# A change to a kernel

A Trainium2 kernel in raw Bass. Each change is traced through the code before it is run; then its result is given, and at the end why.

## The inputs

From the reference program:

~~~python
kernel_name = 'mk_early_fusion_embed_d1_tok_img768_r4_804004'
~~~

The reference program's inputs, by name, type and shape:

~~~text
x: float32 [64, 3, 64, 64]
x_txt: int32 [64, 77]
mask_BS_i1_0: int32 [64, 77]
pos_BS: int32 [64, 77]
mask_BS_i0_1: int32 [64, 77]
itok_BS_0_3: int32 [64, 77]
itok_BS_0_9: int32 [64, 77]
L0_tok_W: float32 [192, 768]
L0_tok_b: float32 [192]
L0_txt_W_word: float32 [30522, 192]
L0_txt_W_type: float32 [2, 192]
L0_txt_W_pos: float32 [128, 192]
L0_txt_W_match_ent: float32 [2, 192]
L0_txt_W_sf_ent: float32 [4, 192]
L0_txt_W_match_tok: float32 [2, 192]
L0_txt_W_sf_tok: float32 [4, 192]
L0_txt_W_etype: float32 [10, 192]
L0_txt_W_atype_ent: float32 [2, 192]
L0_txt_W_amatch: float32 [4, 192]
L0_txt_ln_gamma: float32 [192]
L0_txt_ln_beta: float32 [192]
L0_attn_w_qkv: float32 [192, 768]
L0_attn_temp: float32 [12, 1]
L0_attn_w_out: float32 [768, 192]
L0_attn_b_out: float32 [192]
L0_ffn_P: float32 [8, 192, 16]
L0_ffn_C: float32 [8, 64, 16]
L0_ffn_W1: float32 [8, 64, 16, 32]
L0_ffn_b1: float32 [8, 64, 32]
L0_ffn_W2: float32 [8, 64, 32, 16]
L0_ffn_b2: float32 [8, 64, 16]
L0_ffn_G1: float32 [128, 64]
L0_ffn_g1b: float32 [64]
L0_ffn_G2: float32 [64, 192]
L0_ffn_g2b: float32 [192]
~~~

## The kernel

This version passes the check below. Parts that the changes do not touch are left out, as marked.

~~~python
from contextlib import ExitStack
import numpy as np
import concourse.bass as bass
from concourse import mybir
from concourse.alu_op_type import AluOpType as ALU
ACT = mybir.ActivationFunctionType
AX = mybir.AxisListType
F32 = mybir.dt.float32
BF16 = mybir.dt.bfloat16
I32 = mybir.dt.int32
B = 64
NI, NT = 16, 77
N = NI + NT
TOK = B * N
# ... lines 15 to 25 left out
UT = UB * N
ST = 124
SUB = UT // ST
UNITS = B // UB
S, R, M, H, G = 8, 16, 64, 32, 64
E = S * M
TN = 496
TILES = TOK // TN
TSUB = TN // ST
EB, KH = M // 16, H // 8
PAIRS = S // 2
BLOCKS = 2 * EB
QUADS = BLOCKS * PAIRS
ZP = [0, 0, 0, 1, 1, 2]
WP = [0, 1, 2, 0, 1, 0]
ZROWS = 6 * R + 3
SENTINEL = -3.0e38
LATE = 28200
ARENA = 38840
# ... lines 45 to 77 stand in the diff
    return SLOT_OF[x] % RING
def bank_user_before(tile, x):
    at = SLOT_OF[x] - RING
    while True:
        if at < 0:
            at, tile = at + len(SLOTS), tile - 1
        user = SLOTS[at]
# ... lines 85 to 92 stand in the diff
            return ctx.enter_context(nc.semaphore(name))
        def sb(name, shape, dt=F32):
            return ctx.enter_context(nc.sbuf_tensor(name, shape, dt))
        h0 = nc.dram_tensor("h0_scratch", (TOK, D), F32, kind="Internal").ap()
        h1d = nc.dram_tensor("h1_scratch", (TOK, D), F32, kind="Internal").ap()
        zq = nc.dram_tensor("z_parts", (3, S * R, TOK), BF16, kind="Internal").ap()
        bq = nc.dram_tensor("bias_codes", (S * R, TOK), F32, kind="Internal").ap()
        gq = nc.dram_tensor("gates", (E, TOK), F32, kind="Internal").ap()
        ident = sb("ident", [128, 128])
        w1s = sb("w1_stack", [ZROWS, E * H], BF16)
        w2p = sb("w2_pad", [128, S * 16, 32])
        b2p = sb("b2_pad", [128, PAIRS, 32])
        g1w = sb("g1w", [128, G])
        g1b = sb("g1b", [G, 1])
        g2w = sb("g2w", [G + 1, D])
        arena = sb("arena", [128, ARENA])
        class Carver:
            def __init__(self, start=0, end=ARENA):
                self.at, self.end = start, end
            def __call__(self, rows, shape, dt=F32):
                words = int(np.prod(shape)) * (2 if dt == BF16 else 4)
                words = -(-words // 4)
                ap = arena[0:rows, self.at:self.at + words]
                self.at += words
                assert self.at <= self.end, self.at
# ... lines 118 to 125 left out
        code_bank = ctx.enter_context(nc.psum_tensor("code", [128, 512], F32))
        pair0, pair1 = ring[:, 0:2], ring[:, 2:4]
        banks = [ring[:, 4], ring[:, 5], ring[:, 6], code_bank]
        c1 = Carver(0, LATE)
        xt = c1(128, [KC, B * NI])
        cr = Carver(c1.at - KC * B * NI, c1.at + 512)
# ... lines 132 to 134 left out
        w2f = cr(128, [EB, S, KH * R])
# ... lines 136 to 163 left out
        b1f = c1(32, [EB, 128])
        b2f = c1(128, [PAIRS, R])
# ... lines 166 to 180 left out
        attended_end = c2.at
# ... lines 182 to 210 left out
        h1 = c2(ST, [SUB, D])
        zf = c2(128, [UT])
        zr = c2(128, [UT])
        zh = c2(128, [3, UT], BF16)
        sc = c2(ST, [SUB, S, M + 8])
        v8 = c2(ST, [SUB, S, 8])
        v4 = c2(ST, [SUB, S, 8])
        mr = c2(ST, [SUB, S, M + 8])
        sd = c2(ST, [SUB, E])
        se = c2(ST, [SUB, E])
        gu = c2(ST, [SUB, E])
        gs = c2(ST, [SUB, S])
        gr = c2(ST, [SUB, S])
        gg = c2(ST, [SUB, E])
        ct = Carver(LATE, LATE + 3 * 1024 + 3 * 256)
        gh = ct(128, [4, UT])
        bt = ct(128, [UT])
        c3 = Carver()
        gst = c3(128, [2, PAIRS, TN])
# ... lines 230 to 237 stand in the diff
        h1t = c3(ST, [TSUB, D])
        outt = c3(ST, [2, TSUB, D])
        s_w = sem("weights_loaded")
        s_w1f, s_w2f, s_b2f = sem("w1_raw_loaded"), sem("w2_raw_loaded"), sem("b2_raw_loaded")
        s_const = sem("pool_constants")
        s_cstd = sem("dve_constants")
        s_zero = sem("constants_zeroed")
        s_wc, s_ws = sem("w1_cast_to_part"), sem("w1_rest_taken")
        s_bc = sem("b2_placed")
        s_w2c = sem("w2_placed")
        s_stack = sem("w1_stack_written")
        s_xt = sem("patches_loaded")
        s_tl = sem("text_tables_loaded")
        s_ix = sem("word_ids_loaded")
        s_tneg, s_xm = sem("means_negated"), sem("mean_taken_off")
        s_word = [sem("words_gathered0"), sem("words_gathered1")]
        s_oh, s_tps, s_emb, s_tst = sem("onehots_made"), sem("table_rows_summed"), sem("emb_summed"), sem("text_stats")
        s_tmv, s_tve, s_trs, s_tn = sem("text_moments"), sem("text_var_eps"), sem("text_rstd"), sem("text_normed")
        s_tmul, s_to = sem("text_scaled"), sem("text_ready")
# ... lines 257 to 271 left out
        s_wv, s_wsq = sem("w_copied"), sem("w_squared")
        s_nm, s_inv, s_L = sem("norms_floored"), sem("norms_inverted"), sem("head_weights")
        s_lg, s_lt, s_lm, s_pe = sem("logits"), sem("logits_tempered"), sem("logits_max"), sem("logits_exp")
        s_pr, s_pi, s_ps, s_pse, s_pix = (sem("pi_recip"), sem("pi_made"), sem("pi_sum"), sem("pi_sum_eps"),
                                          sem("pi_complete"))
        s_pb = sem("pi_spread")
        s_wpi, s_rsc = sem("w_pi"), sem("pi_scale_copied")
        s_w2pi = sem("w2_pi")
        s_dt, s_ds, s_dm, s_na = sem("dots_summed"), sem("dots_scaled"), sem("dots_negated"), sem("neg_attn")
        s_o, s_hp, s_h1, s_h1d = sem("attended"), sem("out_product"), sem("h1_ready"), sem("h1_stored")
        s_z, s_zf, s_z1, s_zr, s_z2, s_z3, s_zd = (sem("z_product"), sem("z_copied"), sem("z_part1"), sem("z_rest"),
                                                   sem("z_part2"), sem("z_part3"), sem("z_stored"))
        s_sp, s_sc, s_v8, s_v4, s_mr = (sem("scores"), sem("scores_copied"), sem("top8"), sem("top4"),
                                        sem("chosen_marked"))
        s_sd, s_se, s_gu, s_gs, s_gr, s_gg = (sem("scores_shifted"), sem("scores_exp"), sem("gates_raw"),
                                              sem("gates_summed"), sem("gates_recip"), sem("gates_ready"))
        s_gt, s_gc, s_gd = sem("gates_transposed"), sem("gates_copied"), sem("gates_stored")
        s_gl = [sem(f"gates_loaded{q}") for q in range(2)]
        s_zl = [sem(f"codes_loaded{q}") for q in range(2)]
# ... lines 291 to 297 stand in the diff
            held = [(sm, v if isinstance(v, int) else eng.to_reg(v)) for sm, v in waits]
            if any(not isinstance(v, int) for _, v in held):
                eng.wait_ge(s_const, 1)
            for sm, v in held:
                wait(eng, sm, v)
        def duo_banks(duo):
            low = bank_of((duo, 0))
            assert duo not in WRAPS
            return ring[:, low:low + 2, 0:TN]
        def duo_bank(duo, k):
            return ring[:, bank_of((duo, k)), 0:TN]
        def gt_bank(s):
            return (banks[0], banks[1], pair1[:, 1])[s]
        def chunk(s, hb, k):
            return (s * KH + k) * EB + hb
        h0_b = h0.rearrange("(b n) d -> b n d", b=B)
        h0_u = h0.rearrange("(u s p) d -> u p s d", s=SUB, p=ST)
        h1_u = h1d.rearrange("(u s p) d -> u p s d", s=SUB, p=ST)
        h1_t = h1d.rearrange("(u s p) d -> u p s d", s=TSUB, p=ST)
        out_t = t["out"].rearrange("b n d -> (b n) d").rearrange("(u s p) d -> u p s d", s=TSUB, p=ST)
        gq_w = gq.rearrange("(q e) t -> e q t", e=128)
        gq_r = gq.rearrange("(j o m) t -> o m j t", j=PAIRS, o=2)
        zq_r = zq.rearrange("p (j o r) t -> p o r j t", j=PAIRS, o=2)
        def units_first(ap, e):
            return ap.rearrange("p (e k m h) -> p e k h m", e=EB, k=KH, m=16)[:, e]
        def stacked(ap, e):
            return ap.rearrange("p (k h e m) -> p e k h m", e=EB, k=KH, m=16)[:, e]
        s_wnow = sem("word_indices_placed")
        s_bp, s_bt, s_bd, s_bl = (sem("bias_product"), sem("bias_copied"), sem("bias_stored"),
                                  sem("bias_loaded"))
        s_cb = sem("bias_added")
# ... lines 329 to 344 left out
        block = ctx.enter_context(nc.Block())
        @block.sync
        def _(sp):
# ... lines 348 to 350 left out
            sp.dma_start(pos_ids, t["pos_ids"][0:1, :].to_broadcast([128, B * NT])).then_inc(s_tl, 16)
            sp.dma_start(wpos, t["w_pos"]).then_inc(s_tl, 16)
            sp.dma_start(wsmall, t["w_small"]).then_inc(s_tl, 16)
            sp.dma_start(tgam, t["gamma"][0:1, :].to_broadcast([TT, D])).then_inc(s_tl, 16)
            sp.dma_start(tbet, t["beta"][0:1, :].to_broadcast([TT, D])).then_inc(s_tl, 16)
# ... lines 356 to 358 left out
            for s in range(S):
                sp.dma_start(b1f[KH * s:KH * s + KH],
                             t["b1"][16 * s:16 * s + 16].rearrange("(e k) x -> k e x", e=EB)).then_inc(s_w1f, 16)
# ... lines 362 to 369 left out
            sp.dma_start(bout, t["b_out"][0:1, :].to_broadcast([ST, D])).then_inc(s_w2l, 16)
# ... lines 371 to 386 left out
            w2_from = t["w2"].rearrange("(m g a) (s e x) -> a e g m s x", m=16, a=2, s=S, e=EB)
            for a in range(2):
                for e in range(EB):
                    for g in range(EB):
                        rows = slice(64 * a + 16 * e, 64 * a + 16 * e + 16)
                        sp.dma_start(w2f[rows, g], w2_from[a, e, g]).then_inc(s_w2f, 16)
            with sp.Fori(0, 4) as pr:
# ... lines 394 to 429 left out
            for i in range(6):
                sp.dma_start(w1s[R * i:R * i + R].rearrange("r (s x) -> r s x", s=S),
                             w1h[:, WP[i]]).then_inc(s_stack, 16)
            for p in range(3):
                sp.dma_start(w1s[6 * R + p:6 * R + p + 1], b1h[:, p]).then_inc(s_stack, 16)
            for i in range(4):
                pass_sp(i)
            with sp.Fori(4, UNITS - 1) as i:
# ... lines 438 to 440 left out
            def load_codes(tile, half):
                for i in range(6):
                    sp.dma_start(zst[R * i:R * i + R, half],
                                 zq_r[ZP[i], half, :, :, bass.ds(tile * TN, TN)]).then_inc(s_zl[half], 16)
            def load_gates(tile, o):
                for h in range(2):
                    sp.dma_start(gst[64 * h:64 * h + 64, o],
                                 gq_r[o, :, :, bass.ds(tile * TN, TN)]).then_inc(s_gl[o], 16)
# ... lines 449 to 458 left out
            def load_bias(tile):
                wait_apart(sp, (s_cb, tile))
                sp.dma_start(bias_t, bq[:, bass.ds(tile * TN, TN)]).then_inc(s_bl, 16)
# ... lines 462 to 471 left out
            def refill(tile, o):
                wait_apart(sp, (s_hp1, DUOS * (tile - 1) + DUOS // 2 * (o + 1)))
                load_codes(tile, o)
                last = DUOS // 2 * (o + 1) - 1
                wait_apart(sp, (s_gat, dve_gated(tile - 1, last)), (s_pg, pool_gated(tile - 1, last)))
# ... lines 477 to 479 left out
            with sp.Fori(0, (TILES - 2) // 2) as i:
# ... lines 481 to 487 left out
            load_bias(TILES - 1)
            store_out(TILES - 2, 0)
            load_h1(TILES - 1)
            store_out(TILES - 1, 1)
            for par in range(2):
                wait_apart(sp, (s_od[par], 16 * (TILES // 2 + 1)))
        @block.gpsimd
        def _(pool):
            p_ = nc.gpsimd
            p_.iota(iota_i, pattern=[[0, 1]], base=0, channel_multiplier=1).then_inc(s_const, 1)
            p_.memset(ones_row, 1.0)
            p_.memset(mhalf, -0.5).then_inc(s_const, 1)
            def gather(jj, par):
                wait_apart(pool, (s_emb, jj - 1))
                p_.tensor_copy(wnow[:, par], widx[:, bass.ds(4 * jj, 4)]).then_inc(s_wnow, 1)
                wait_apart(pool, (s_wnow, jj + 1))
                for bb in range(4):
                    p_.indirect_dma_start(
                        word[:, par, bb], None, t["w_word"],
                        bass.IndirectOffsetOnAxis(ap=wnow[:, par, bb:bb + 1], axis=0)).then_inc(s_word[par], 16)
            def text_rstd(jj):
                wait_apart(pool, (s_tmv, jj + 1))
                p_.tensor_scalar_add(tve, tmv[:, :, 1], EPS_TXT).then_inc(s_tve, 1)
                pool.wait_ge(s_tve, jj + 1)
                p_.tensor_tensor(trs, tve, mhalf, ALU.pow).then_inc(s_trs, 1)
# ... lines 513 to 516 left out
            p_.affine_select(out=ident[:], in_=ident[:], compare_op=ALU.not_equal, fill=1.0, base=0,
# ... lines 518 to 520 left out
            p_.affine_select(out=maskh, in_=maskh, compare_op=ALU.is_ge, fill=0.0, base=0,
                             pattern=[[128, CH], [-64, HEADS]], channel_multiplier=1).then_inc(s_c2, 1)
            pool.wait_ge(s_c2, 1)
            p_.affine_select(out=maskh, in_=maskh, compare_op=ALU.is_ge, fill=0.0, base=63,
# ... lines 525 to 527 left out
            for b in range(UB):
                v = headsel[:, b].rearrange("p c (o d) -> p c o d", o=2)
                p_.affine_select(out=v, in_=v, compare_op=ALU.not_equal, fill=1.0, base=-32 * b,
# ... lines 531 to 533 left out
            with pool.Fori(0, 3) as pr:
# ... lines 535 to 541 left out
            p_.memset(lsel, 0.0)
            p_.memset(mh2, -0.5).then_inc(s_c2, 1)
            pool.wait_ge(s_c2, 7)
            def rstd(k, u, eps):
                wait_apart(pool, (s_mv[k], u + 1), (s_xn[k], u))
                p_.tensor_scalar_add(ve[k], mv[k][:, :, 1], eps).then_inc(s_ve[k], 1)
                pool.wait_ge(s_ve[k], u + 1)
                p_.tensor_tensor(rs[k], ve[k], mh2, ALU.pow).then_inc(s_rs[k], 1)
            def z_rest(u):
                pool.wait_ge(s_z1, u + 1)
                p_.tensor_tensor(zr, zf, zh[:, 0], ALU.subtract).then_inc(s_zr, 1)
            def z_part3(u):
                pool.wait_ge(s_z2, u + 1)
                p_.tensor_tensor(zh[:, 2], zr, zh[:, 1], ALU.subtract).then_inc(s_z3, 1)
            def shift(u, s):
                pool.wait_ge(s_v8, SUB * u + s + 1)
                wait(pool, s_se, SUB * u)
                p_.tensor_tensor(sd[:, s].rearrange("p (a b) -> p a b", a=S), sc[:, s, :, 0:M],
                                 v8[:, s, :, 0:1].to_broadcast([ST, S, M]), ALU.subtract).then_inc(s_sd, 1)
            def gates(u, s):
                pool.wait_ge(s_gr, SUB * u + s + 1)
                wait(pool, s_gt, SUB * u)
                p_.tensor_tensor(gg[:, s].rearrange("p (a b) -> p a b", a=S),
                                 gu[:, s].rearrange("p (a b) -> p a b", a=S),
                                 gr[:, s].unsqueeze(2).to_broadcast([ST, S, M]), ALU.mult).then_inc(s_gg, 1)
            def w2_pi(u, c):
                pool.wait_ge(s_wpi, CH * u + c + 1)
                p_.tensor_tensor(w2pi[:, c], wpi[:, c], wv[:, c], ALU.mult).then_inc(s_w2pi, 1)
            def attended(u, c):
# ... lines 571 to 574 left out
                p_.tensor_tensor(o, o, natt[:, c].unsqueeze(2).to_broadcast([128, UB, N]), ALU.mult).then_inc(s_o, 1)
            def residual_biased(u):
                pool.wait_ge(s_xr, 16 * (u + 1))
                wait(pool, s_h1, u)
                p_.tensor_tensor(xb, xr, bout.unsqueeze(1).to_broadcast([ST, SUB, D]), ALU.add).then_inc(s_xb, 1)
# ... lines 580 to 600 left out
                    z_part3(g)
                    gates(g, 0)
                    shift(g, 2)
                if has(b):
                    residual_biased(b)
                if has(g):
                    gates(g, 1)
                    gates(g, 2)
                if has(a + 1):
                    rstd("A", a + 1, EPS_LN)
            pool.wait_ge(s_w2l, 16 * (6 + UB + S))
            rstd("A", 0, EPS_LN)
            for i in range(4):
                pass_pool(i)
            with pool.Fori(4, UNITS - 1) as i:
                pass_pool(i)
            for i in range(UNITS - 1, UNITS + 2):
                pass_pool(i)
            stage2_over(pool)
# ... lines 620 to 648 stand in the diff
            def image(k):
                act.wait_ge(s_ips, k + 1)
                wait(act, s_idma[k % 2], 16 * (k // 2))
                a_.copy(img[:, k % 2], banks[k % 2][:, 0:D]).then_inc(s_iev, 1)
                act.wait_ge(s_iev, k + 1)
                act.dma_start(h0_b[8 * k:8 * k + 8, 0:NI, :], img[:, k % 2]).then_inc(s_idma[k % 2], 16)
            def mean_off(jj):
                act.wait_ge(s_tneg, jj + 1)
                wait(act, s_tmul, jj - 1)
                for bb in range(4):
                    last = a_.activation(tnorm[:, jj % 2, bb], emb[:, jj % 2, D * bb:D * bb + D], ACT.Identity,
                                         bias=tneg[:, bb:bb + 1])
                last.then_inc(s_xm, 1)
            def b2_placed():
                for o in range(2):
                    rows = slice(64 * o, 64 * o + 64)
                    last = a_.copy(b2p[rows, :, 16 * o:16 * o + 16], b2f[rows])
                last.then_inc(s_bc, 1)
            for jj in range(JJ):
# ... lines 668 to 674 left out
                if jj == 7:
                    act.wait_ge(s_w1f, 16 * (S + 1))
                    for e in range(EB):
                        a_.copy(stacked(w1h[:, 0], e), units_first(w1f, e))
                    a_.copy(b1h[:, 0].rearrange("p (h x) -> p h x", h=8),
# ... lines 680 to 683 left out
                if jj == 8:
                    act.wait_ge(s_w2f, 16 * 2 * EB * EB)
                    w2v = w2f.rearrange("p g (j o) (k r) -> p g o j k r", o=2, r=R)
                    w2o = w2p[:].rearrange("p (j o k g) c -> p g o j k c", j=PAIRS, o=2, k=KH)
                    for g in range(EB):
                        for o in range(2):
                            last = a_.copy(w2o[:, g, o, :, :, 16 * o:16 * o + 16], w2v[:, g, o])
                    last.then_inc(s_w2c, 1)
                if jj == 9:
                    act.wait_ge(s_ws, 1)
                    a_.copy(w1h[:, 1], w1r)
                    a_.copy(b1h[:, 1], b1r).then_inc(s_wc, 1)
            stage1_over(act)
            def xT(k, u):
                act.wait_ge(s_tp[k], u + 1)
                a_.copy(xt0[k], banks[0][:, 0:UT])
                a_.copy(xt1[k], banks[1][0:D1, 0:UT]).then_inc(s_xt_[k], 1)
            def w_copy(u, c):
# ... lines 702 to 704 left out
                a_.copy(wv[:, c], src).then_inc(s_wv, 1)
                for b in range(UB):
                    last = a_.activation(wsq[:, c, N * b:N * b + N], src[:, N * b:N * b + N], ACT.Square,
                                         accum_out=n2[:, c, b:b + 1])
                last.then_inc(s_wsq, 1)
            def copy_bias(u):
                act.wait_ge(s_bp, u + 1)
                wait(act, s_bd, 16 * u)
                a_.copy(bt, pair1[:, 0, 0:UT]).then_inc(s_bt, 1)
            def z_copies(u):
# ... lines 715 to 717 left out
                a_.copy(zf, pair1[:, 1, 0:UT]).then_inc(s_zf, 1)
                a_.copy(zh[:, 0], pair1[:, 1, 0:UT]).then_inc(s_z1, 1)
            def z_part2(u):
                act.wait_ge(s_zr, u + 1)
                a_.copy(zh[:, 1], zr).then_inc(s_z2, 1)
            def scores_copy(u, s):
# ... lines 724 to 726 left out
                a_.copy(sc[:, s, :, 0:M], banks[2][0:ST, :].rearrange("p (a b) -> p a b", a=S)).then_inc(s_sc, 1)
            def logits_exp(u):
                act.wait_ge(s_lm, u + 1)
                a_.activation(pe_, lg, ACT.Exp, bias=nmax, accum_out=psm).then_inc(s_pe, 1)
            def scores_exp(u, s):
                act.wait_ge(s_sd, SUB * u + s + 1)
                wait(act, s_gu, SUB * u)
                a_.activation(se[:, s], sd[:, s], ACT.Exp).then_inc(s_se, 1)
            def gates_copy(u, s):
# ... lines 736 to 739 left out
                a_.copy(gh[:, :, ST * s:ST * s + ST],
# ... lines 741 to 774 left out
            with act.Fori(4, UNITS) as i:
                pass_act(i)
            for i in range(UNITS, UNITS + 2):
                pass_act(i)
            copy_bias(UNITS - 1)
            stage2_over(act)
            act.wait_ge(s_ones, 2)
            act.wait_ge(s_w, 64)
            def gelu(tile, duo):
                act.wait_ge(s_hp1, DUOS * tile + duo + 1)
                to_pool = hid[:, POOL_DUOS.index(duo) % 2] if duo in POOL_DUOS else None
                if duo in POOL_DUOS:
                    wait(act, s_pg, pool_gated(tile, duo) - 2)
                if duo in WRAPS:
                    for k in range(2):
                        product = duo_bank(duo, k)
                        last = a_.activation(product if to_pool is None else to_pool[:, k], product,
                                             ACT.Gelu_apprx_tanh)
                    last.then_inc(s_hid, 1)
                else:
# ... lines 795 to 803 stand in the diff
                              bias=g1b[:]).then_inc(s_y1, 1)
            def tile_act(tile, first):
# ... lines 806 to 819 stand in the diff
            v_ = nc.vector
            v_.memset(ident[:], 0.0)
            v_.memset(tempc, 0.0)
            v_.memset(cbd, 0.0)
            v_.memset(maskh, 1.0)
            v_.memset(headsel, 0.0)
            v_.memset(b2p[:], 0.0)
            v_.memset(w2p[:], 0.0).then_inc(s_zero, 1)
            dve.wait_ge(s_const, 1)
            v_.tensor_copy(iota_f, iota_i).then_inc(s_cstd, 1)
            dve.wait_ge(s_tl, 16 * 7)
            v_.tensor_scalar(small_ids[0:2], small_ids[0:2], 0, None, ALU.is_gt).then_inc(s_cstd, 1)
            dve.wait_ge(s_cstd, 2)
            def onehots(jj, par):
                wait(dve, s_tps, jj - 1)
                v_.tensor_scalar(ohp[:, par].rearrange("p a b -> p (a b)"), pos_ids[:, bass.ds(jj * 448, 448)],
                                 iota_f, None, ALU.is_equal)
                v_.tensor_scalar(ohs[:, par].rearrange("p a b -> p (a b)"), small_ids[:, bass.ds(jj * 448, 448)],
                                 rowidx, None, ALU.is_equal).then_inc(s_oh, 1)
            def scaled(jj, par):
                dve.wait_ge(s_xm, jj + 1)
                dve.wait_ge(s_trs, jj + 1)
                for bb in range(4):
                    last = v_.scalar_tensor_tensor(out=tmul[:, bb], in0=tnorm[:, par, bb], scalar=trs[:, bb:bb + 1],
                                                   in1=tgam, op0=ALU.mult, op1=ALU.mult)
                last.then_inc(s_tmul, 1)
            def shifted(jj, par):
                dve.wait_ge(s_tmul, jj + 1)
                wait(dve, s_todma[par], use_count(jj, par))
                v_.tensor_tensor(tout[:, par], tmul, tbet.unsqueeze(1).to_broadcast([TT, 4, D]),
                                 ALU.add).then_inc(s_to, 1)
# ... lines 851 to 854 left out
            def text_step(jj, par):
# ... lines 856 to 863 left out
                v_.tensor_tensor(emb[:, par].rearrange("p (a b) -> p a b", a=2),
                                 (pair0, pair1)[par][0:TT, :, 0:2 * D],
                                 word[:, par].rearrange("p (a b) d -> p a (b d)", a=2), ALU.add).then_inc(s_emb, 1)
# ... lines 867 to 879 left out
                v_.tensor_scalar(tneg, tmv[:, :, 0], -1.0, None, ALU.mult).then_inc(s_tneg, 1)
# ... lines 881 to 883 left out
            with dve.Fori(0, 3) as pr:
# ... lines 885 to 889 left out
            for e in range(EB):
# ... lines 891 to 914 left out
            def norm(k, u, src, s):
# ... lines 916 to 918 left out
                one = v_.tensor_scalar(xn[k][:, s], src[:, s], mv[k][:, s, 0:1], rs[k][:, s:s + 1],
                                       ALU.subtract, ALU.mult)
# ... lines 921 to 936 left out
            def raw(u, s):
# ... lines 938 to 941 left out
                v_.scalar_tensor_tensor(out=gu[:, s].rearrange("p (a b) -> p a b", a=S), in0=mr[:, s, :, 0:M],
                                        scalar=CHOSEN, in1=se[:, s].rearrange("p (a b) -> p a b", a=S),
                                        op0=ALU.is_equal, op1=ALU.mult).then_inc(s_gu, 1)
            def raw_sum(u, s):
                dve.wait_ge(s_gu, SUB * u + s + 1)
                v_.tensor_reduce(gs[:, s], gu[:, s].rearrange("p (a b) -> p a b", a=S), AX.X, ALU.add).then_inc(s_gs, 1)
# ... lines 948 to 953 left out
            def pi_made(u):
                dve.wait_ge(s_pr, u + 1)
                v_.tensor_scalar(pi[:, 0:N], pe_, prc, None, ALU.mult).then_inc(s_pi, 1)
            def pi_sum(u):
                dve.wait_ge(s_pi, u + 1)
                v_.tensor_reduce(pss, pi[:, 0:N], AX.X, ALU.add).then_inc(s_ps, 1)
            def pi_sum_eps(u):
                dve.wait_ge(s_ps, u + 1)
                v_.tensor_scalar(pse, pss, 1e-8, None, ALU.add).then_inc(s_pse, 1)
# ... lines 963 to 965 left out
            def w_pi(u, c):
                dve.wait_ge(s_pb, CH * u + c + 1)
                pb = pair0[:, c % 2, 0:UB * (N + 1)].rearrange("p (b n) -> p b n", b=UB)
                v_.tensor_tensor(wpi[:, c].rearrange("p (b n) -> p b n", b=UB),
                                 wv[:, c].rearrange("p (b n) -> p b n", b=UB), pb[:, :, 0:N],
                                 ALU.mult).then_inc(s_wpi, 1)
                v_.tensor_copy(rsc[:, c], pb[:, :, N]).then_inc(s_rsc, 1)
            def attn_dots(u, c):
                dve.wait_ge(s_w2pi, CH * u + c + 1)
                v_.tensor_reduce(dots[:, c], w2pi[:, c].rearrange("p (b n) -> p b n", b=UB), AX.X,
                                 ALU.add).then_inc(s_dt, 1)
            def neg_attn(u):
                dve.wait_ge(s_dt, CH * (u + 1))
                dve.wait_ge(s_rsc, CH * (u + 1))
                v_.tensor_tensor(dsc, dots, rsc, ALU.mult).then_inc(s_ds, 1)
                dve.wait_ge(s_ds, u + 1)
                v_.tensor_scalar(dmi, dsc, -1.0, -1.0, ALU.mult, ALU.add).then_inc(s_dm, 1)
# ... lines 983 to 990 left out
            def head_weights(u):
                dve.wait_ge(s_inv, u + 1)
                for b in range(UB):
                    last = v_.tensor_tensor(lsel[:, b, :, 0:HEADS], maskh,
                                            inv[:, :, b:b + 1].to_broadcast([128, CH, HEADS]), ALU.mult)
                last.then_inc(s_L, 1)
            def logits_max(u):
                dve.wait_ge(s_lg, u + 1)
                v_.tensor_scalar(lg, pair1[:, 0, 0:N], tempc, None, ALU.mult).then_inc(s_lt, 1)
                dve.wait_ge(s_lt, u + 1)
                v_.tensor_reduce(nmax, lg, AX.X, ALU.max, negate=True).then_inc(s_lm, 1)
            def residual(u, half):
                if half == 0:
# ... lines 1004 to 1006 left out
                    v_.tensor_tensor(h1[:, 0:2], banks[3][0:ST, 0:2 * D].rearrange("p (a b) -> p a b", a=2),
                                     xb[:, 0:2], ALU.add)
                else:
                    v_.tensor_tensor(h1[:, 2], banks[2][0:ST, 0:D], xb[:, 2], ALU.add).then_inc(s_h1, 1)
            def pass_dve(i):
# ... lines 1012 to 1021 left out
                if has(g) and not has(b):
                    v_.memset(zst[96:ZROWS], 1.0).then_inc(s_ones, 1)
# ... lines 1024 to 1075 left out
                    pi_complete(a)
                if has(a + 1):
                    for s in range(SUB):
                        norm("A", a + 1, x0, s)
                if has(b):
                    residual(b, 0)
                    residual(b, 1)
                if has(b):
                    dve.wait_ge(s_h1, b + 1)
                    bn_stats("G", b, h1)
            dve.wait_ge(s_x0, 16)
            bn_stats("A", 0, x0)
            bn_aggr("A", 0)
            for s in range(SUB):
                norm("A", 0, x0, s)
            for i in range(4):
                pass_dve(i)
            with dve.Fori(4, UNITS - 1) as i:
                pass_dve(i)
# ... lines 1095 to 1117 stand in the diff
                    dve.wait_ge(s_h1l, 16 * (tile + 1))
                    if isinstance(tile, int):
                        dve.wait_ge(s_od[par], 16 * (tile // 2 + 1))
                    else:
                        wait(dve, s_od[par], 8 * (tile - par) + 16)
                v_.tensor_tensor(outt[:, par, 2 * half:2 * half + 2],
                                 ring[0:ST, bank_of((f"f2_{half}", 0)), 0:2 * D].rearrange("p (a b) -> p a b", a=2),
                                 h1t[:, 2 * half:2 * half + 2], ALU.add).then_inc(s_out, 1)
            def tile_dve(tile, par, first):
                for duo in range(DUOS):
# ... lines 1128 to 1141 stand in the diff
        def _(pe):
            t_ = nc.tensor
            def image(k):
                wait(pe, s_iev, k - 1)
                for c in range(KC):
                    t_.matmul(banks[k % 2][:, 0:D], xt[:, c, 128 * k:128 * k + 128], wtok[:, c],
                              start=(c == 0), stop=False)
                t_.matmul(banks[k % 2][:, 0:D], ones_row, tokb, start=False, stop=True).then_inc(s_ips, 1)
            def tables(jj, par):
                pe.wait_ge(s_oh, jj + 1)
                wait(pe, s_emb, jj - 1)
                for bb in range(4):
                    o = (pair0, pair1)[par][0:TT, bb // 2, D * (bb % 2):D * (bb % 2) + D]
                    t_.matmul(o, ohp[:, par, bb], wpos, start=True, stop=False)
                    last = t_.matmul(o, ohs[:, par, bb], wsmall, start=False, stop=True)
                last.then_inc(s_tps, 1)
            pe.wait_ge(s_tl, 16 * 7)
            tables(0, 0)
            tables(1, 1)
# ... lines 1161 to 1167 left out
            with pe.Fori(0, 2) as pr:
# ... lines 1169 to 1174 left out
            def transposes(k, u, other_done):
                pe.wait_ge(s_xn[k], u + 1)
                wait(pe, *other_done)
                for s in range(SUB):
                    t_.transpose(banks[0][:, ST * s:ST * s + ST], xn[k][:, s, 0:128], ident[0:ST, 0:ST])
                    last = t_.transpose(banks[1][0:D1, ST * s:ST * s + ST], xn[k][:, s, 128:D],
                                        ident[0:ST, 0:ST])
                last.then_inc(s_tp[k], 1)
            def w_product(u, c):
# ... lines 1184 to 1190 left out
                t_.matmul(o, wq0[:, 128 * c:128 * c + 128], xt0["A"], start=True, stop=False)
                t_.matmul(o, wq1[:, 128 * c:128 * c + 128], xt1["A"], start=False, stop=True).then_inc(s_wp, 1)
            def bias(u):
                pe.wait_ge(s_gc, SUB * (u + 1))
                wait(pe, s_lt, u + 3 if has(u + 2) else UNITS)
                for j in range(PAIRS):
                    mm = t_.matmul(pair1[32 * j:32 * j + 32, 0, 0:UT], b2p[:, j], gh[:, j], start=True, stop=True)
                mm.then_inc(s_bp, 1)
            def z_product(u):
                pe.wait_ge(s_xt_["G"], u + 1)
                wait(pe, s_gc, SUB * u)
                t_.matmul(pair1[:, 1, 0:UT], pz0, xt0["G"], start=True, stop=False)
                t_.matmul(pair1[:, 1, 0:UT], pz1, xt1["G"], start=False, stop=True).then_inc(s_z, 1)
            def scores(u, s):
# ... lines 1205 to 1208 left out
                t_.matmul(banks[2][0:ST, :], zf[:, ST * s:ST * s + ST], cbd, start=True, stop=True).then_inc(s_sp, 1)
            def logits(u):
                pe.wait_ge(s_L, u + 1)
                wait(pe, s_bt, u - 2)
                for b in range(UB):
                    for c in range(CH):
                        last = t_.matmul(pair1[32 * b:32 * b + 32, 0, 0:N], lsel[:, b, c],
                                         wsq[:, c, N * b:N * b + N], start=(c == 0), stop=(c == CH - 1))
                last.then_inc(s_lg, 1)
            def spread_pi(u, c):
# ... lines 1219 to 1223 left out
                for b in range(UB):
                    last = t_.matmul(pair0[:, c % 2, (N + 1) * b:(N + 1) * (b + 1)], headsel[:, b, c],
                                     pi, start=True, stop=True)
                last.then_inc(s_pb, 1)
            def gates_transposed(u, s):
                pe.wait_ge(s_z1, u + 1)
                pe.wait_ge(s_gg, SUB * u + s + 1)
                for q in range(4):
                    last = t_.transpose(gt_bank(s)[:, ST * q:ST * q + ST], gg[:, s, 128 * q:128 * q + 128],
                                        ident[0:ST, 0:ST])
                last.then_inc(s_gt, 1)
            def out_product(u, s):
# ... lines 1236 to 1241 left out
                for c in range(CH):
                    last = t_.matmul(o, wpi[:, c, ST * s:ST * s + ST], wout[:, c], start=(c == 0), stop=(c == CH - 1))
# ... lines 1244 to 1286 left out
            with pe.Fori(4, UNITS) as i:
                pass_pe(i)
            for i in range(UNITS, UNITS + 2):
                pass_pe(i)
            bias(UNITS - 1)
            pe.wait_ge(s_bt, UNITS)
            pe.wait_ge(s_gc, SUB * UNITS)
            pe.wait_ge(s_stack, 16 * 9)
            pe.wait_ge(s_ones, 1)
            pe.wait_ge(s_w, 64)
            def bank_free(tile, x):
                before, (user, piece) = bank_user_before(tile, x)
                if user == "f1":
                    wait(pe, s_y1, before)
                elif user == "f2_0":
                    wait(pe, s_out, 2 * before - 1)
                elif user == "f2_1":
                    wait(pe, s_out, 2 * before)
                elif user in POOL_DUOS:
                    wait(pe, s_hid, DUOS * before + user + 1)
# ... lines 1307 to 1335 stand in the diff
                    bank_free(during, ("f1", 0))
                pe.wait_ge(s_cb, tile + 1)
                pe.wait_ge(s_h1l, 16 * (tile + 1))
                t_.matmul(ring[0:G, bank_of(("f1", 0)), 0:TN], g1w[:], code, start=True, stop=True).then_inc(s_f1, 1)
            def out2(tile, half, during):
                at = (f"f2_{half}", 0)
                if during is not None:
                    bank_free(during, at)
                pe.wait_ge(s_y1, tile + 1)
                for k in range(2):
                    x = ST * (2 * half + k)
# ... lines 1347 to 1383 stand in the diff
def kernel(**inputs):
    import concourse.bacc as bacc
    from concourse.bass_utils import run_bass_kernel_spmd as run
    a = {k: np.ascontiguousarray(v) for k, v in inputs.items()}
    def ids(x):
        return x.reshape(4, 16, 11, 7).transpose(2, 0, 1, 3)
    m10, m01 = a["mask_BS_i1_0"], a["mask_BS_i0_1"]
    i3, i9 = a["itok_BS_0_3"], a["itok_BS_0_9"]
    tables = [("L0_txt_W_type", m10), ("L0_txt_W_match_tok", m10), ("L0_txt_W_match_ent", m01),
              ("L0_txt_W_sf_tok", i3), ("L0_txt_W_sf_ent", i3), ("L0_txt_W_etype", i9),
              ("L0_txt_W_atype_ent", m10)]
    rows = [a[n].shape[0] for n, _ in tables]
    arrays = {
        "x": a["x"].reshape(64, 3, 4, 16, 4, 16).transpose(1, 3, 5, 0, 2, 4).reshape(768, 1024),
        "tok_w": a["L0_tok_W"].T,
        "tok_b": a["L0_tok_b"].reshape(1, -1),
        "word_ids": ids(a["x_txt"]).transpose(2, 3, 0, 1).reshape(112, 44),
        "pos_ids": ids(a["pos_BS"]).reshape(1, -1),
        "small_ids": np.concatenate([np.repeat(ids(i).reshape(1, -1), r, 0) for (_, i), r in zip(tables, rows)]),
# ... lines 1403 to 1433 left out
~~~

## The check

Each version is built for the chip and then run in the instruction-level simulator with its race detector on. The run must end, and the outputs must be finite and agree with the reference within bounds. A version can fail by a data race, a semaphore race, a deadlock, NaN or inf, wrong values, a read of memory that it has not written, or a refusal by the build. The simulator fills memory that was never written with NaN and refuses most reads of bytes that still belong to an earlier tile. The race detector takes semaphore waits and drains, with what follows from them, as order. Queue order serves between TensorE's matmuls and transposes, except in the row-tile case below; on another engine it does not order a compute instruction's write after an earlier compute instruction's read, whatever the distance. It also counts as data races, when nothing orders them, two engines on one PSUM bank and 32-partition quadrant, reads included; two matmuls from different row tiles of one tiling mode into one bank and quadrant; and two Pool instructions in which different Q7 cores both read or both write the same 16 partitions, the cores being counted from each operand's start partition. A wait on an engine's compute instruction covers its earlier compute instructions. Most reads of SBUF or PSUM bytes last written under another tensor's name are refused, padding included.

## Change 1, to the kernel above

~~~diff
--- before.py
+++ after.py
@@ -45,33 +45,31 @@
 CHOSEN = 3.0e38
 EPS_TXT, EPS_LN = 1e-12, 1e-5
 DUOS = 2 * QUADS
-POOL_DUOS = [d for d in range(DUOS) if d % 3 == 0]
-DVE_LIST = [d for d in range(DUOS) if d not in POOL_DUOS]
+POOL_DUOS = [d for d in range(DUOS) if d % 11 in (1, 4, 7, 9)]
+DVE_DUOS = [d for d in range(DUOS) if d not in POOL_DUOS]
 RING = 7
-AHEAD = 4
-BIAS_AFTER = 12
-OUT1_AT, OUT2_AT = 8, (11, 13)
+LAG = 4
+SPACES = 8
+BIAS_AFTER = 7
+OUT1_AT, OUT2_AT = 21, (27, 31)
 def ring_slots():
     slots = []
     for d in range(DUOS):
         slots += [(d, 0), (d, 1)]
-        for q, name in ((OUT1_AT, "f1"), (OUT2_AT[0], "f2_0"), (OUT2_AT[1], "f2_1")):
-            if d == 2 * q + AHEAD + 1:
+        for at, name in ((OUT1_AT, "f1"), (OUT2_AT[0], "f2_0"), (OUT2_AT[1], "f2_1")):
+            if d == at:
                 slots.append((name, 0))
     return slots + [None] * (-len(slots) % RING)
 SLOTS = ring_slots()
 SLOT_OF = {x: i for i, x in enumerate(SLOTS) if x}
 WRAPS = [d for d in range(DUOS) if SLOT_OF[d, 0] % RING == RING - 1]
-SPLIT = [d for d in DVE_LIST if d % 2 == 0 or d in WRAPS]
-DVE_GATES = len(DVE_LIST) + len(SPLIT)
 def wait(eng, sem, value):
     if isinstance(value, int) and value <= 0:
         return
     eng.wait_ge(sem, value)
 def dve_gated(tile, duo, piece=1):
-    before = sum(1 + (d in SPLIT) for d in DVE_LIST if d < duo)
-    own = 0 if duo not in DVE_LIST else 1 + piece if duo in SPLIT else 1
-    return DVE_GATES * tile + before + own
+    before = sum(d < duo for d in DVE_DUOS)
+    return 2 * (len(DVE_DUOS) * tile + before) + (1 + piece if duo in DVE_DUOS else 0)
 def pool_gated(tile, duo):
     return len(POOL_DUOS) * tile + sum(d <= duo for d in POOL_DUOS)
 def bank_of(x):
@@ -85,8 +83,12 @@
         if user and not (isinstance(tile, int) and tile <= 0 and isinstance(user[0], str)):
             return tile, user
         at -= RING
-def first_of_half_block(duo, mine):
-    return not any(d in mine for d in range(duo - duo % 8 + duo % 2, duo, 2))
+def first_of_quad(duo, mine):
+    return duo % 2 == 0 or duo - 1 not in mine
+def parts(duo):
+    quad = duo // 2
+    block, k = divmod(quad, KH)
+    return quad, block, k, 2 * (duo % 2)
 def build(nc, t):
     with ExitStack() as ctx:
         def sem(name):
@@ -230,8 +232,7 @@
         zst = c3(ZROWS, [2, PAIRS, TN], BF16)
         assert c3.at <= attended_end
         hid = c3(128, [2, 2, TN])
-        gated = c3(128, [2, PAIRS, KH, TN])
-        comb = c3(128, [TN])
+        gated = c3(128, [SPACES, PAIRS, TN])
         code = c3(128, [TN])
         y1 = c3(G + 1, [TN])
         bias_t = c3(128, [TN])
@@ -291,7 +292,7 @@
         s_ones = sem("one_rows_set")
         s_hp1, s_hid = sem("hidden_product"), sem("hidden_gelu")
         s_gat, s_pg = sem("hidden_gated"), sem("hidden_gated_by_pool")
-        s_code, s_comb = sem("chunk_decoded"), sem("code_copied")
+        s_code = sem("chunk_decoded")
         s_f1, s_y1, s_f2, s_out = sem("g1_product"), sem("g1_gelu"), sem("g2_product"), sem("out_added")
         s_h1l, s_od = sem("h1_loaded"), [sem("out_stored0"), sem("out_stored1")]
         def wait_apart(eng, *waits):
@@ -620,29 +621,21 @@
             pool.wait_ge(s_ones, 1)
             p_.memset(y1[G:G + 1], 1.0).then_inc(s_ones, 1)
             def gate_duo(tile, duo):
-                quad, a = divmod(duo, 2)
-                block, j = divmod(quad, PAIRS)
+                quad, block, k, j = parts(duo)
                 if duo == first_pool[block // EB]:
                     pool.wait_ge(s_gl[block // EB], 32 * (tile + 1))
-                if first_of_half_block(duo, POOL_DUOS):
-                    wait(pool, s_code, QUADS * tile + PAIRS * (block - 2) + 2 * a + 2)
+                if first_of_quad(duo, POOL_DUOS):
+                    wait(pool, s_code, QUADS * tile + quad - SPACES + 1)
                 pool.wait_ge(s_hid, DUOS * tile + duo + 1)
-                p_.tensor_tensor(gated[:, block % 2, j, 2 * a:2 * a + 2], hid[:, POOL_DUOS.index(duo) % 2],
-                                 gst[:, block // EB, j].unsqueeze(1).to_broadcast([128, 2, TN]),
-                                 ALU.mult).then_inc(s_pg, 1)
-            def add_bias(tile):
-                wait_apart(pool, (s_comb, tile + 1), (s_bl, 16 * (tile + 1)))
-                p_.tensor_tensor(code, comb, bias_t, ALU.add).then_inc(s_cb, 1)
+                p_.tensor_tensor(gated[:, quad % SPACES, j:j + 2], hid[:, POOL_DUOS.index(duo) % 2],
+                                 gst[:, block // EB, j:j + 2], ALU.mult).then_inc(s_pg, 1)
             first_pool = [min(d for d in POOL_DUOS if d >= DUOS // 2 * o) for o in range(2)]
             def pool_tile(tile, first):
                 for duo in POOL_DUOS:
                     gate_duo(tile, duo)
-                    if duo == BIAS_AFTER and not first:
-                        add_bias(tile - 1)
             pool_tile(0, True)
             with pool.Fori(1, TILES) as tile:
                 pool_tile(tile, False)
-            add_bias(TILES - 1)
         @block.scalar
         def _(act):
             a_ = nc.scalar
@@ -795,9 +788,6 @@
                     product = duo_banks(duo)
                     a_.activation(product if to_pool is None else to_pool, product,
                                   ACT.Gelu_apprx_tanh).then_inc(s_hid, 1)
-            def copy_code(tile):
-                act.wait_ge(s_code, QUADS * (tile + 1))
-                a_.copy(comb, code_bank[:, 0:TN]).then_inc(s_comb, 1)
             def gelu_out(tile):
                 act.wait_ge(s_f1, tile + 1)
                 a_.activation(y1[0:G], ring[0:G, bank_of(("f1", 0)), 0:TN], ACT.Gelu_apprx_tanh,
@@ -806,14 +796,11 @@
                 for duo in range(DUOS):
                     gelu(tile, duo)
                     if not first:
-                        if duo == 9:
-                            copy_code(tile - 1)
-                        if duo == 2 * OUT1_AT + 5:
+                        if duo == OUT1_AT:
                             gelu_out(tile - 1)
             tile_act(0, True)
             with act.Fori(1, TILES) as tile:
                 tile_act(tile, False)
-            copy_code(TILES - 1)
             gelu_out(TILES - 1)
         @block.vector
         def _(dve):
@@ -1095,23 +1082,21 @@
             for i in range(UNITS - 1, UNITS + 2):
                 pass_dve(i)
             stage2_over(dve)
-            first_dve = [min(d for d in DVE_LIST if d >= DUOS // 2 * o) for o in range(2)]
+            first_dve = [min(d for d in DVE_DUOS if d >= DUOS // 2 * o) for o in range(2)]
             def gate_duo(tile, duo):
-                quad, a = divmod(duo, 2)
-                block, j = divmod(quad, PAIRS)
+                quad, block, k, j = parts(duo)
                 if duo == first_dve[block // EB]:
                     dve.wait_ge(s_gl[block // EB], 32 * (tile + 1))
-                if first_of_half_block(duo, DVE_LIST):
-                    wait(dve, s_code, QUADS * tile + PAIRS * (block - 2) + 2 * a + 2)
+                if first_of_quad(duo, DVE_DUOS):
+                    wait(dve, s_code, QUADS * tile + quad - SPACES + 1)
                 dve.wait_ge(s_hid, DUOS * tile + duo + 1)
-                if duo in SPLIT:
-                    for k in range(2):
-                        v_.tensor_tensor(gated[:, block % 2, j, 2 * a + k], duo_bank(duo, k),
-                                         gst[:, block // EB, j], ALU.mult).then_inc(s_gat, 1)
-                else:
-                    v_.tensor_tensor(gated[:, block % 2, j, 2 * a:2 * a + 2], duo_banks(duo),
-                                     gst[:, block // EB, j].unsqueeze(1).to_broadcast([128, 2, TN]),
-                                     ALU.mult).then_inc(s_gat, 1)
+                for p in range(2):
+                    v_.tensor_tensor(gated[:, quad % SPACES, j + p], duo_bank(duo, p),
+                                     gst[:, block // EB, j + p], ALU.mult).then_inc(s_gat, 1)
+            def add_bias(tile):
+                dve.wait_ge(s_code, QUADS * (tile + 1))
+                dve.wait_ge(s_bl, 16 * (tile + 1))
+                v_.tensor_tensor(code, code_bank[:, 0:TN], bias_t, ALU.add).then_inc(s_cb, 1)
             def add_out(tile, half, par):
                 dve.wait_ge(s_f2, 2 * tile + half + 1)
                 if half == 0:
@@ -1128,14 +1113,17 @@
                     if duo not in POOL_DUOS:
                         gate_duo(tile, duo)
                     if not first:
+                        if duo == BIAS_AFTER:
+                            add_bias(tile - 1)
                         for half in range(2):
-                            if duo == 2 * OUT2_AT[half] + 3:
+                            if duo == OUT2_AT[half]:
                                 add_out(tile - 1, half, 1 - par)
             tile_dve(0, 0, True)
             with dve.Fori(0, (TILES - 2) // 2) as i:
                 for k in range(2):
                     tile_dve(2 * i + 1 + k, 1 - k, False)
             tile_dve(TILES - 1, 1, False)
+            add_bias(TILES - 1)
             add_out(TILES - 1, 0, 1)
             add_out(TILES - 1, 1, 1)
         @block.tensor
@@ -1307,29 +1295,27 @@
                 else:
                     wait(pe, s_gat, dve_gated(before, user, piece))
             def hidden(tile, duo):
-                quad, a = divmod(duo, 2)
-                block, j = divmod(quad, PAIRS)
-                o, hb = divmod(block, EB)
+                quad, block, k, j = parts(duo)
+                o, eb = divmod(block, EB)
                 if duo % (DUOS // 2) == 0:
                     pe.wait_ge(s_zl[o], 96 * (tile + 1))
-                for k in range(2):
-                    bank_free(tile, (duo, k))
-                    x = chunk(2 * j + o, hb, 2 * a + k) * 128
-                    mm = t_.matmul(duo_bank(duo, k), w1s[:, x:x + 128], zst[:, o, j],
+                for p in range(2):
+                    bank_free(tile, (duo, p))
+                    x = chunk(2 * (j + p) + o, eb, k) * 128
+                    mm = t_.matmul(duo_bank(duo, p), w1s[:, x:x + 128], zst[:, o, j + p],
                                    start=True, stop=True)
                 mm.then_inc(s_hp1, 1)
-            def decode(tile, block, k):
-                if k % 2 == 0:
-                    needed = 2 * (PAIRS * block + PAIRS - 1) + k // 2
-                    pe.wait_ge(s_gat, dve_gated(tile, needed))
-                    pe.wait_ge(s_pg, pool_gated(tile, needed))
-                if k == 0 and block == 0:
-                    wait(pe, s_comb, tile)
+            def decode(tile, quad):
+                pe.wait_ge(s_gat, dve_gated(tile, 2 * quad + 1))
+                pe.wait_ge(s_pg, pool_gated(tile, 2 * quad + 1))
+                if quad == 0:
+                    wait(pe, s_cb, tile)
+                block, k = divmod(quad, KH)
                 o, eb = divmod(block, EB)
                 for j in range(PAIRS):
                     mm = t_.matmul(code_bank[32 * j:32 * j + 32, 0:TN], w2p[:, chunk(2 * j + o, eb, k)],
-                                   gated[:, block % 2, j, k], start=(block == 0 and k == 0),
-                                   stop=(block == BLOCKS - 1 and k == KH - 1), skip_group_check=True)
+                                   gated[:, quad % SPACES, j], start=(quad == 0), stop=(quad == QUADS - 1),
+                                   skip_group_check=True)
                 mm.then_inc(s_code, 1)
             def out1(tile, during):
                 if during is not None:
@@ -1347,37 +1333,25 @@
                     mm = t_.matmul(ring[0:ST, bank_of(at), D * k:D * k + D], y1[:, x:x + ST], g2w[:],
                                    start=True, stop=True)
                 mm.then_inc(s_f2, 1)
-            def tile_pe(tile, first, last):
-                def hidden_ahead(quad, ahead):
-                    duo = 2 * quad + ahead
-                    if duo < DUOS:
+            def tile_pe(tile, first):
+                for quad in range(QUADS):
+                    for duo in (2 * quad, 2 * quad + 1):
                         hidden(tile, duo)
-                    elif not last:
-                        hidden(tile + 1, duo - DUOS)
-                def decode_next(quad):
-                    block, k = divmod(quad - PAIRS, KH)
-                    if block >= 0:
-                        decode(tile, block, k)
+                        if not first:
+                            if duo == OUT1_AT:
+                                out1(tile - 1, tile)
+                            for half in range(2):
+                                if duo == OUT2_AT[half]:
+                                    out2(tile - 1, half, tile)
+                    if quad >= LAG:
+                        decode(tile, quad - LAG)
                     elif not first:
-                        decode(tile - 1, BLOCKS - 1, k)
-                for quad in range(QUADS):
-                    hidden_ahead(quad, AHEAD)
-                    hidden_ahead(quad, AHEAD + 1)
-                    decode_next(quad)
-                    if not first:
-                        if quad == OUT1_AT:
-                            out1(tile - 1, tile)
-                        for half in range(2):
-                            if quad == OUT2_AT[half]:
-                                out2(tile - 1, half, tile)
-            for duo in range(AHEAD):
-                hidden(0, duo)
-            tile_pe(0, True, False)
-            with pe.Fori(1, TILES - 1) as tile:
-                tile_pe(tile, False, False)
-            tile_pe(TILES - 1, False, True)
-            for k in range(KH):
-                decode(TILES - 1, BLOCKS - 1, k)
+                        decode(tile - 1, quad - LAG + QUADS)
+            tile_pe(0, True)
+            with pe.Fori(1, TILES) as tile:
+                tile_pe(tile, False)
+            for quad in range(QUADS - LAG, QUADS):
+                decode(TILES - 1, quad)
             out1(TILES - 1, None)
             out2(TILES - 1, 0, None)
             out2(TILES - 1, 1, None)
~~~

### Trace

1. The diff, hunk by hunk.
- Constants: `POOL_DUOS` becomes `d % 11 in (1, 4, 7, 9)`, and `SPLIT` goes. Ring slots for f1, f2_0 and f2_1 follow duos 21, 27 and 31. `dve_gated` counts two per DVE duo.
- Helpers: `first_of_quad` and `parts`. A quad is now one (block, k), and a duo is two values of j.
- SBUF: `gated` becomes [8, 4, TN] and `comb` is removed, with `s_comb`.
- Pool: `gate_duo` is reindexed and loses `add_bias`.
- ACT: `copy_code` is removed and `gelu_out` comes at duo 21.
- DVE: two pieces per duo; `add_bias` reads `code_bank`.
- PE: `hidden`, `decode` and `tile_pe` are reordered, with no hidden work ahead across tiles and a decode lag of 4 quads.

2. Constants: EB = 4, KH = 4, PAIRS = 4, BLOCKS = 8, QUADS = 32, DUOS = 64. The new Pool list is 1,4,7,9, 12,15,18,20, 23,26,29,31, 34,37,40,42, 45,48,51,53, 56,59,62, which is 23 duos. The old list, multiples of 3 from 0 to 63, had 22. DVE has 41 duos and thus 82 increments of `s_gat` per tile.

3. Ring: duos 0 to 21 take slots 2d and 2d+1, and f1 takes 44. Duos 22 to 27 take 2d+1 and 2d+2, and f2_0 takes 57. Duos 28 to 31 take 58 to 65, and f2_1 takes 66. Duos 32 to 63 take 2d+3 and 2d+4, up to 130. Two pads give 133 = 19 × 7, so the banks repeat per tile. Wraps are 3, 10, 17, 27, 30, 33, 40, 47, 54 and 61. f1, f2_0 and f2_1 fall outside those, and `gelu` treats wraps by single pieces.

4. Does `gated` have its reuse guarded? Space `quad % SPACES` is rewritten after `wait(..., s_code, QUADS * tile + quad - SPACES + 1)`. For quad 8 of tile 0 that is 1, the decode of quad 0. For quad 0 of tile 1 it is 25, the decode of quad 24, which used space 0. Where an engine's first duo of a quad is the odd one, `duo - 1 not in mine` makes it wait as well. Total size is 32·TN floats, as before, and `comb` is gone. Guarded.

5. Does `decode` read finished gates? `dve_gated(tile, 2 * quad + 1)` and `pool_gated(tile, 2 * quad + 1)` include both duos of the quad. For quad 0 these are DVE 2 (duo 0; duo 1 is Pool's) and Pool 1, both correct. The matmul index `chunk(2 * j + o, eb, k)` agrees with `hidden`'s `chunk(2 * (j + p) + o, eb, k)`.

6. `add_bias` on DVE: `s_code` ≥ 32(tile+1) covers the last decode. The next tile's first decode waits `s_cb` ≥ tile, so PE does not write `code_bank` during the read. Is `code` still being read by `out1` of the tile before? That matmul precedes the awaited decodes in the TensorE queue, and the Trainium skill's TensorE page says matmuls complete in program order. The wait therefore covers it. The one PSUM input with an SBUF input `bias_t` is legal on VectorE.

7. Deadlock around the lag: in tile t, PE runs hidden 0 to 7, with decodes 28 to 31 of t-1 after quads 0 to 3. `add_bias(t-1)` stands at DVE duo 7 and needs decode 31. Hidden 7 takes slots 14 and 15, whose earlier users are (3,1) and (4,0); DVE handles duo 3 before `add_bias`, and ACT frees duo 4. No cycle appears. `gelu_out` at ACT duo 21 follows `out1` at PE duo 21, and `out2` at 27 needs `s_y1` from it. This also moves forward.

8. Is the pair of `hid` buffers still guarded? ACT writes `hid[:, POOL_DUOS.index(duo) % 2]` after `wait(act, s_pg, pool_gated(tile, duo) - 2)`. Pool reads the same index expression and then increments `s_pg`. Within a tile, the use two places back has the same parity, so the wait is right. Across tiles the parity depends on the list length. With 22, index 21 used buffer 1 and the next tile's index 0 used buffer 0. With 23, index 22 (duo 62) uses buffer 0, and index 0 (duo 1) of the next tile uses buffer 0 again.

9. Numbers for tile 1, duo 1: `pool_gated(1, 1) - 2` = 23 + 1 - 2 = 22. Pool's count reaches 22 at duo 59, index 21, buffer 1. Pool's read of buffer 0 for duo 62 is increment 23 and is not awaited. ACT may overwrite `hid[:, 0]` during that read.

10. Could another chain order it? `gelu(1, 1)` also waits `s_hp1` ≥ 66. PE's `hidden(1, 1)` uses slots 2 and 3, whose predecessors are slots 128 = (62,1) and 129 = (63,0). For 62, `bank_free` waits `s_hid` only, which is ACT's own count. For 63 it waits `s_gat`. DVE's duo 63 waits `s_hid` and, as first of its quad, `s_code` ≥ 24, meaning decode 23, which needs Pool only through duo 47.

11. Duo 0 of tile 1 uses slots 0 and 1, with predecessors 126 = (61,1) and 127 = (62,0): again DVE and `s_hid`. PE's decode of quad 31, which awaits all 23 Pool gates, comes after hidden 7 of tile 1. Decode 27, the last before hidden 0, needs Pool only through duo 55. None of these includes increment 23.

12. `hidden(1, 0)` also waits `s_zl[0]`. The printed `refill` for half 0 issues `load_codes` after a wait on `s_hp1` at the middle of the previous tile; its `s_pg` wait, for duo 31, comes after that load. Part of the caller's order on sync is left out; a half-0 refill has no printed reason to await duo 62. `copy_code`, which made ACT wait on `s_code` for a whole tile, is gone and in any case stood at duo 9.

13. Later boundaries repeat it: duo 1 of tile t waits 23t - 1 while the last reader is increment 23t. After that, duo 4 (buffer 1) waits 23t, which is more than it needs, since buffer 1's last reader was duo 59.

14. Ranking: steps 4 to 7 show no fault. Steps 8 to 12 leave an ACT write to `hid[:, 0]` unordered with a Pool read of the same bytes, at the first tile boundary. A semaphore order is missing whatever the timing, so the detector should report a data race; wrong values would depend on the schedule and rank below. The forecast is a data race on `hid`.

Verdict before the run: it fails with a data race (chance of passing: 4 in 100).

### Result

The version failed with a data race.

~~~text
RaceCondition: Single-core race (core 0)
WRITE(arena) without proper synchronization with prior op READ(arena) which is Pool instruction #518, but this WRITE is only synchronized with Pool instructions through #517.
Prior Instruction I-1269 :  PL TensorTensor wait:S[hidden_gelu]>=63 out=[dt.float32@arena_set+21824:[[38840, 128], [1, 992]]] in=[dt.float32@arena_set+5952:[[38840, 128], [1, 992]], dt.float32@arena_set+1984:[[38840, 128], [1, 992]]] op=AluOpType.mult  update:S[hidden_gated_by_pool]++1
Current Instruction I-2249 : ACT Activation wait:S[hidden_gated_by_pool]>=R[Activation_tmp_2246] out=[dt.float32@arena_set+5952:[[38840, 128], [1, 992]]] in=[dt.float32@ring_set+1024:[[3584, 128], [512, 2], [1, 496]], 0, 1, 0] func=ActivationFunctionType.Gelu_apprx_tanh  update:S[hidden_gelu]++1
~~~

## Trying a fix

Steps 8 and 9 found this fault. The message gives the ACT write at arena offset 5952, `hid[:, 0]`, ordered only through Pool #517, while Pool's #518 still reads it. Index 0 after 23 gates needs a wait one gate back.

~~~diff
--- before.py
+++ after.py
@@ -778,5 +778,6 @@
                 to_pool = hid[:, POOL_DUOS.index(duo) % 2] if duo in POOL_DUOS else None
                 if duo in POOL_DUOS:
-                    wait(act, s_pg, pool_gated(tile, duo) - 2)
+                    back = 1 if len(POOL_DUOS) % 2 and duo == POOL_DUOS[0] else 2
+                    wait(act, s_pg, pool_gated(tile, duo) - back)
                 if duo in WRAPS:
                     for k in range(2):
~~~

Duo 1 of tile t now waits for 23t gates, which includes duo 62's read; tile 0 waits for nothing. Duo 4 already waits for 23t, and later duos look two places back within the tile. The new wait cannot close a cycle on the printed lines: Pool's duo 62 needs its own gelu and decode 23, both earlier. What remains is a second fault in the reordered PE work or the sync order left out. Chance of passing: 88 in 100.

The patched version passed the check.

The pass confirms that one gate back for duo 1 orders the write with the detector on, and that the wait closes no deadlock; the patched version was not run on a chip. The patch cures the fault and keeps all 23 Pool duos. It makes ACT's duo 1, and the ACT work queued behind it, wait for Pool's read for duo 62. The printed lines show no other place to mend.

## Why change 1 failed

The code's count decides: a buffer picked by list index modulo 2 restarts its parity each tile, while a semaphore count runs on across tiles, so "minus 2" reaches the last reader only if the list is even. The same wait was right in the first kernel because its 22 duos are an even number. A chip can be harmed: the Trainium skill's architecture page calls unsynced concurrent access to the same memory a real hazard. How often it would strike is not run.

The trace in hindsight. The forecast was right. Steps 8 and 9 decided it: the gap of one gate that they counted is the gap in the message. Steps 10 and 11 hold: the predecessors are slots 126 to 129, and a wait for 24 decodes reaches Pool only through duo 47. Step 12 leaned on the sync caller's left-out lines; the result settles that nothing there ordered duo 62's read. The patched version's pass agrees with steps 4 to 7, which found no second fault.

To carry over. When a change resizes a list whose index modulo 2 picks a buffer, check that its length is even, or that the wait, the buffer index or another order allows for an odd one, as the patch does: by itself, a wait of "count minus 2" running across loop trips covers the last reader of the first entry's buffer only if the parity carries over the trip boundary. With n buffers the same holds for the length modulo n and "count minus n".
